# A change to a kernel

A Trainium2 kernel in raw Bass. Each change is traced through the code before it is run; then its result is given, and at the end why.

## The inputs

From the reference program:

~~~python
kernel_name = 'mk_seq_preln_d1_jaxref_r4_206d28'
~~~

The reference program's inputs, by name, type and shape:

~~~text
L0_attn_x: float32 [8, 1024, 256]
L0_attn_Wqkv: float32 [256, 768]
L0_attn_Wo: float32 [256, 256]
L0_attn_bo: float32 [256]
L0_ffn_cn_w1: float32 [256, 256]
L0_ffn_cn_b1: float32 [256]
L0_ffn_cn_w2: float32 [256, 128]
L0_ffn_cn_b2: float32 [128]
L0_ffn_cn_w3: float32 [128, 64]
L0_ffn_cn_b3: float32 [64]
L0_ffn_cn_w4: float32 [64, 1]
L0_ffn_cn_b4: float32 [1]
L0_ffn_gc_w1: float32 [256, 128]
L0_ffn_gc_b1: float32 [128]
L0_ffn_gc_w2: float32 [128, 64]
L0_ffn_gc_b2: float32 [64]
L0_ffn_gc_w3: float32 [64, 1]
L0_ffn_gc_b3: float32 [1]
L0_ffn_adaptive_range: float32 [1]
~~~

## The kernel

This version passes the check below. Parts that the changes do not touch are left out, as marked.

~~~python
import numpy as np
import concourse.bass as bass
from concourse import mybir
from contextlib import ExitStack
F32 = mybir.dt.float32
BF16 = mybir.dt.bfloat16
ALU = mybir.AluOpType
ACT = mybir.ActivationFunctionType
AX = mybir.AxisListType
B, T, C = 8, 1024, 256
H, D = 16, 16
P = 128
TB = T // P
KT = C // P
CW = 512
NC = T // CW
HG = 4
NG = H // HG
CYCLES = 3
F1, F2, F3 = 256, 128, 64
EPS = 1e-5
BASE = 0.1
NEG = -1.0e30
Q_PARTS = [0, 0, 1, 1, 0, 2]
K_PARTS = [0, 1, 0, 1, 2, 0]
ROWS = D * len(Q_PARTS)
ROWS_S = ROWS + 3
UNITS = ([(i, 0, P * (i + 1)) for i in range(4)] + [(i, 0, CW) for i in range(4, 8)]
         + [(i, 1, P * (i - 3)) for i in range(4, 8)])
STEPS = [(c, j, CW - max(0, P * (j - 4 * c))) for c in range(NC) for j in range(4 * (c + 1))]
NS = len(STEPS)
NU = len(UNITS)
AG = NU * HG
DIAG = [s for s in range(NS) if STEPS[s][1] >= 4 * STEPS[s][0]]
LAST = [max(s for s in range(NS) if STEPS[s][0] == c) for c in range(NC)]
NX = NG * NS
UNITS_Y = [12, 6, 0, 4, 4]
TURN_X = {7: 1, 19: 2, 32: 3}
XIN_X, RES_X, BO_X = 2, 4, 8
STATS_X, AGGR_X, RSTD_X, APPLY_X = 5, 9, 10, 11
TURNED_X = 15
UNIT_X, UNIT_GAP = 21, 3
RAW, COS, ROT, PART0, REM, PART1, PART2 = 2, 2, 2, 3, 4, 4, 5
LOAD_X = 37
HALF_X = dict(load=26, recip=30, spread=33, norm=38)
FFN = []
for turn in range(NC * CYCLES):
    FFN.append((turn // NC, turn % NC, 1, 0))
    if turn > 0:
        FFN.append(((turn - 1) // NC, (turn - 1) % NC, 4, 0))
    FFN += [(turn // NC, turn % NC, 1, 1), (turn // NC, turn % NC, 2, 0), (turn // NC, turn % NC, 3, 0)]
FFN.append((CYCLES - 1, NC - 1, 4, 0))
FL = len(FFN)
UNITS_F = {(1, 0): 1, (4, 0): 2, (1, 1): 2, (2, 0): 3, (3, 0): 0}
Y_AFTER = {(CYCLES - 1, 1, 3, 0): (0, 1), (CYCLES - 1, 1, 4, 0): (2, 3)}
TURN_Y = (1, 1, 1, 0)
N_Y = sum(UNITS_Y) + sum(UNITS_F[i[2:]] for i in FFN)
N_X = NG * AG - N_Y
UNITS_X = {t: min(HG, N_X - HG * t) for t in range(-(-N_X // HG))}
def rope_unit(tick, after=0):
    u, rest = divmod(tick - after - UNIT_X, UNIT_GAP)
    return u if rest == 0 and 0 <= u < 8 else None
def rope_tile(u):
    return (u // 2) % 2, u // 4, u % 2
B1, B2, B3, B4, GB1, GB2, GB3, AR, W4, GW3 = 0, 2, 3, 4, 5, 6, 7, 8, 9, 10
NCOLS = 11
def program(nc, x, wqkv, wo, bo, w1, w2, w3, gw1, gw2, cols, cos_t, sin_t, out):
    x_v = x.rearrange("b (t p) c -> b p t c", p=P)
    out_v = out.rearrange("b (t p) c -> b p t c", p=P)
    with ExitStack() as ctx:
        def sb(name, shape, dt=F32):
            return ctx.enter_context(nc.sbuf_tensor(name, shape, dt))
        def sem(name):
            return ctx.enter_context(nc.semaphore(name))
        q_dram = nc.dram_tensor("q_parts_dram", (C, 3, T), BF16, kind="Internal").ap()
        k_dram = nc.dram_tensor("k_parts_dram", (C, 3, T), BF16, kind="Internal").ap()
        o_dram = nc.dram_tensor("heads_dram", (H, 32, T), F32, kind="Internal").ap()
        r_dram = nc.dram_tensor("recip_dram", (H, T), F32, kind="Internal").ap()
# ... lines 79 to 91 left out
        sin_s = sb("sin_s", [P, T])
        ident = sb("ident", [P, P])
        sgn = sb("sgn", [P, 1])
        mask = sb("mask", [P, T])
        ones = sb("ones", [P, P])
        power = sb("power", [P, TB])
        xin = sb("xin", [P, TB, C])
        res = sb("res", [P, TB, C])
        xn = sb("xn", [P, TB, C])
        xnT = sb("xnT", [P, KT, T])
        stats = sb("stats", [P, TB, 6])
        mv = sb("mv", [P, 2, TB, 2])
        rstd = sb("rstd", [P, 2, TB])
        raw = sb("raw", [P, 2, CW])
        swp = sb("swp", [P, 2, CW])
        rot = sb("rot", [P, 2, CW])
        parts = sb("parts", [P, 2, 3, CW], BF16)
        V = sb("V", [P, TB, H, 32])
        QS = sb("QS", [ROWS_S, NG, HG, T], BF16)
        KS = sb("KS", [ROWS_S, NG, HG, T], BF16)
        mx = sb("mx", [P, 2, HG, NU])
        mt = sb("mt", [P, HG, TB])
        shf = sb("shf", [HG * TB, 2, P])
        shp = sb("shp", [HG * TB, 3, P], BF16)
        prob = sb("prob", [P, 4, 2, CW])
        osb = sb("osb", [P, 2, T])
        oT = sb("oT", [P, KT, T])
        rec = sb("rec", [P, KT, T])
        prd = rec[:].rearrange("p t (c n) -> p t c n", c=NC)
        den = sb("den", [P, 2, P])
        fT = oT
        gate = sb("gate", [P, NC, CW])
        h1 = prob[:, 0:2]
        h2 = prob[:, 2]
        h3 = prob[:, 3]
        gsum = sb("gsum", [P, KT, NC])
        gh = sb("gh", [P, 2])
        gco = sb("gco", [P, 6])
        ps = ctx.enter_context(nc.psum_tensor("ps", [P, 8, CW], F32))
# ... lines 131 to 133 left out
        x_ld = sem("x_ld")
        r_ld = sem("r_ld")
        n1_mv = sem("n1_mv")
        n1_rs = sem("n1_rs")
        n1 = sem("n1")
# ... lines 139 to 141 left out
        v_ord = sem("v_ord")
# ... lines 143 to 145 left out
        rp_rem = sem("rp_rem")
        rp_p2 = sem("rp_p2")
        rp_rot = sem("rp_rot")
        rp_p0 = sem("rp_p0")
# ... lines 150 to 160 left out
        s_free = sem("s_free")
        sel = sem("sel")
        pv = sem("pv")
# ... lines 164 to 189 left out
        def f_at(b, k, layer, c, half=0):
            return FL * b + FFN.index((k, c, layer, half)) + 1
        def per_chunk(b, k, c):
            return NC * (CYCLES * b + k) + c
        held = {}
        def hold(eng, name, s, value):
            if name not in held:
                held[name] = sem(f"held_{name}")
            eng.wait_ge(s, value)
            eng.sem_inc(held[name], 1)
        def rows(x_phase, y_phase, eng):
            x_phase(-1, True, False)
            y_phase(-1, True, False)
            with eng.Fori(0, B - 1) as i:
                x_phase(i, True, True)
                y_phase(i, True, True)
            x_phase(B - 1, False, True)
            y_phase(B - 1, False, True)
        block = ctx.enter_context(nc.Block())
        @block.sync
        def _(sp):
            for dst, src in ((wqkv_s, wqkv), (wo_s, wo), (w1_s, w1), (w2_s, w2), (gw1_s, gw1)):
                sp.dma_start(dst[:], src.rearrange("(t p) n -> p t n", p=P)).then_inc(w_ld, 16)
            for dst, src in ((w3_s, w3), (gw2_s, gw2), (col, cols), (bo_s, bo),
                             (cos_s, cos_t), (sin_s, sin_t)):
                sp.dma_start(dst[:], src).then_inc(w_ld, 16)
            def store_parts(b, u):
                which, tile, c = rope_tile(u)
                dram = (q_dram, k_dram)[which]
                sp.wait_ge(rp_p1, 8 * b + u + 1)
                sp.wait_ge(rp_p2, 8 * b + u + 1)
                sp.dma_start(dram[tile * P:(tile + 1) * P, :, c * CW:(c + 1) * CW],
                             parts[:, u % 2]).then_inc(p_st[u % 2], 16)
            def load_stack(b, g, main, bands):
                if main:
                    sp.wait_ge(pv, 4 + (NG * (b - 1) + g + 1) * 2 * NS)
                for n in range(2):
                    sp.wait_ge(p_st[n], 16 * (4 * b + 2 * (g // 2 + 1)))
                for r in bands:
                    for st, dram, part in ((KS, k_dram, K_PARTS[r]), (QS, q_dram, Q_PARTS[r])):
                        src = dram[g * HG * D:(g + 1) * HG * D, part, :]
                        sp.dma_start(st[D * r:D * (r + 1), g, :, :],
                                     src.rearrange("(j d) t -> d j t", d=D)).then_inc(stk[g], 16)
            def shift(b, g):
                sp.wait_ge(p_ord, (NG * b + g + 1) * 4)
                for m in range(3):
                    sp.dma_start(QS[ROWS + m:ROWS + m + 1, g, :, :].rearrange("o j (t q) -> o (j t) q", q=P),
                                 shp[:, m, :]).then_inc(m_st, 16)
            def store_out(b, g):
                sp.wait_ge(o_free, 1 + NC * (NG * b + g + 1))
                sp.dma_start(o_dram[g * HG:(g + 1) * HG].rearrange("j d t -> (j d) t"),
                             osb[:, g % 2, :]).then_inc(o_st[g % 2], 16)
            def load_half(b, f):
                for n in range(2):
                    sp.wait_ge(o_st[n], 16 * (2 * b + f + 1))
                heads = slice(8 * f, 8 * f + 8)
                sp.dma_start(den[64 * f:64 * f + 64, 0, :],
                             o_dram[heads, D, :].rearrange("h (t q) -> h t q", q=P)).then_inc(d_ld[f], 16)
                sp.dma_start(oT[:, f, :], o_dram[heads, 0:D, :]).then_inc(o_ld[f], 16)
            def spread(b, f):
                heads = slice(8 * f, 8 * f + 8)
                sp.wait_ge(d_rc, 2 * b + f + 1)
                sp.dma_start(r_dram[heads].rearrange("h (t q) -> h t q", q=P),
                             den[64 * f:64 * f + 64, 1, :]).then_inc(d_st[f], 16)
                sp.wait_ge(d_st[f], 16 * (b + 1))
                sp.dma_start(rec[:, f, :], r_dram[heads, :].unsqueeze(1).to_broadcast([8, D, T]))\
                    .then_inc(r_bc[f], 16)
            def x_phase(b, ahead, main):
                for t in range(NX):
                    if main:
                        if t in TURN_X:
                            shift(b, TURN_X[t])
                        if t > 1 and (t - 1) % NS == 0:
                            store_out(b, (t - 1) // NS - 1)
                        if t == HALF_X["load"]:
                            load_half(b, 0)
                        if t == HALF_X["spread"]:
                            spread(b, 0)
                    if ahead:
                        u = rope_unit(t, PART2)
                        if u is not None:
                            store_parts(b + 1, u)
                        if LOAD_X <= t < LOAD_X + 6:
                            g, third = divmod(t - LOAD_X, 3)
                            load_stack(b + 1, g, main, (2 * third, 2 * third + 1))
            def y_phase(b, ahead, main):
                if main:
                    store_out(b, NG - 1)
                    load_half(b, 1)
                    spread(b, 1)
                if ahead:
                    load_stack(b + 1, 2, main, range(len(Q_PARTS)))
                    shift(b + 1, 0)
                    load_stack(b + 1, 3, main, range(len(Q_PARTS)))
            rows(x_phase, y_phase, sp)
        @block.gpsimd
        def _(pool):
# ... lines 287 to 295 left out
            g.memset(KS[ROWS:ROWS_S], 1.0).then_inc(consts, 1)
            pool.wait_ge(consts, 8)
            g.affine_select(out=ident[:], in_=ident[:], compare_op=ALU.not_equal, fill=1.0, base=0,
                            pattern=[[-1, P]], channel_multiplier=1).then_inc(consts, 1)
            g.affine_select(out=mask[:, T - P:T], in_=mask[:, T - P:T], compare_op=ALU.is_ge, fill=NEG,
                            base=0, pattern=[[-1, P]], channel_multiplier=1).then_inc(consts, 1)
            g.affine_select(out=sgn[:], in_=sgn[:], compare_op=ALU.is_ge, fill=-1.0, base=P // 2 - 1,
                            pattern=[[0, 1]], channel_multiplier=-1).then_inc(consts, 1)
            pool.wait_ge(consts, 11)
            pool.wait_ge(w_ld, 16 * 11)
            def std(count, n, blocks, mv_ready, rs_ready):
                hold(pool, "pool", mv_ready, count + 1)
                r = rstd[:, n, blocks]
                g.tensor_scalar(r, mv[:, n, blocks, 1], EPS, None, ALU.add).then_inc(rs_ready, 1)
                pool.wait_ge(rs_ready, 2 * count + 1)
                g.tensor_tensor(r, r, power[:, blocks], ALU.pow).then_inc(rs_ready, 1)
            def rope(b, t):
                u = rope_unit(t, PART2)
                if u is not None:
                    pool.wait_ge(rp_p1, 8 * b + u + 1)
                    g.tensor_tensor(parts[:, u % 2, 2], swp[:, u % 2], parts[:, u % 2, 1],
                                    ALU.subtract).then_inc(rp_p2, 1)
                u = rope_unit(t, REM)
                if u is not None:
                    pool.wait_ge(rp_p0, 8 * b + u + 1)
                    g.tensor_tensor(swp[:, u % 2], rot[:, u % 2], parts[:, u % 2, 0], ALU.subtract)\
                        .then_inc(rp_rem, 1)
                u = rope_unit(t, COS)
                if u is not None:
                    c = rope_tile(u)[2]
                    pool.wait_ge(prep_ev, 16 * b + 4 + u + 1)
                    if u >= 2:
                        pool.wait_ge(rp_rem, 8 * b + u - 1)
                    g.tensor_tensor(rot[:, u % 2], raw[:, u % 2], cos_s[:, c * CW:(c + 1) * CW],
                                    ALU.mult).then_inc(rp_cos, 1)
            def split_shift(b, gr):
                n = NG * b + gr
                hold(pool, "pool", m_cp, n + 1)
                g.tensor_copy(shp[:, 0], shf[:, 0]).then_inc(p_ord, 1)
                pool.wait_ge(p_ord, 4 * n + 1)
                g.tensor_tensor(shf[:, 1], shf[:, 0], shp[:, 0], ALU.subtract).then_inc(p_ord, 1)
                hold(pool, "pool", p_ord, 4 * n + 2)
                g.tensor_copy(shp[:, 1], shf[:, 1]).then_inc(p_ord, 1)
                pool.wait_ge(p_ord, 4 * n + 3)
                g.tensor_tensor(shp[:, 2], shf[:, 1], shp[:, 1], ALU.subtract).then_inc(p_ord, 1)
            def x_phase(b, ahead, main):
                for t in range(NX):
                    gr, s = t // NS, t % NS
                    if main and s in DIAG:
                        for pair in range(2):
                            hold(pool, "pool", s_free, 2 * (NS * (NG * b + gr) + s) + pair + 3)
                            slot = (2 * s + pair) % 4
                            g.affine_select(out=prob[:, slot, :, 0:P], in_=prob[:, slot, :, 0:P],
                                            compare_op=ALU.is_ge, fill=0.0, base=0,
                                            pattern=[[0, 2], [1, P]], channel_multiplier=-1)\
                                .then_inc(sel, 1)
                    if main and t in TURN_X:
                        split_shift(b, TURN_X[t])
                    if main and BO_X <= t < BO_X + TB:
                        n = t - BO_X
                        pool.wait_ge(r_ld, 16 * (b + 1))
                        g.tensor_tensor(res[:, n], res[:, n], bo_s[:], ALU.add).then_inc(r_bo, 1)
                    if ahead:
                        if t == RSTD_X:
                            std(b + 1, 0, slice(0, TB), n1_mv, n1_rs)
                        rope(b + 1, t)
            def y_phase(b, ahead, main):
                if main:
                    for half in range(2):
                        std(2 * b + half, 1, slice(4 * half, 4 * half + 4), n2_mv, n2_rs)
                for k, c, layer, half in FFN:
                    if ahead and (k, c, layer, half) == TURN_Y:
                        split_shift(b + 1, 0)
                    if main and layer == 4:
                        n = per_chunk(b, k, c)
                        sl = slice(c * CW, (c + 1) * CW)
                        pool.wait_ge(f_cp, 2 * n + 1)
                        g.tensor_tensor(prd[:, 1, c], gate[:, c], fT[:, 0, sl], ALU.mult).then_inc(f_pr, 1)
                        pool.wait_ge(f_pr, n + 1)
                        pool.wait_ge(f_cp, 2 * n + 2)
                        g.tensor_tensor(fT[:, 1, sl], fT[:, 1, sl], prd[:, 1, c], ALU.subtract).then_inc(f_up1, 1)
            rows(x_phase, y_phase, pool)
        @block.scalar
        def _(act):
# ... lines 380 to 382 left out
            act.sem_inc(y_st, 16)
            def load_x(b, dst, s):
                act.dma_start(dst[:], x_v[bass.ds(b, 1)].rearrange("o p t c -> (o p) t c")).then_inc(s, 16)
            def prep_copy(b, n):
                act.wait_ge(prep_mm, 16 * b + n + 1)
                bank = ps[:, 7, :]
                if n < 4:
                    a.activation(xnT[:, n % 2, (n // 2) * CW:(n // 2 + 1) * CW], bank, ACT.Copy)\
                        .then_inc(prep_ev, 1)
                elif n < 12:
                    u = n - 4
                    if u >= 2:
                        act.wait_ge(rp_rot, 8 * b + u - 1)
                    a.activation(raw[:, u % 2], bank, ACT.Copy).then_inc(prep_ev, 1)
                else:
                    v = n - 12
                    a.activation(V[:, 2 * v:2 * v + 2, :, 0:D],
                                 bank.rearrange("p (t h d) -> p t h d", t=2, h=H), ACT.Copy)\
                        .then_inc(prep_ev, 1)
            def rope(b, t):
                u = rope_unit(t, PART0)
                if u is not None:
                    act.wait_ge(rp_rot, 8 * b + u + 1)
                    if u >= 2:
                        act.wait_ge(p_st[u % 2], 16 * (4 * b + u // 2))
                    a.activation(parts[:, u % 2, 0], rot[:, u % 2], ACT.Copy).then_inc(rp_p0, 1)
                u = rope_unit(t, PART1)
                if u is not None:
                    act.wait_ge(rp_rem, 8 * b + u + 1)
                    a.activation(parts[:, u % 2, 1], swp[:, u % 2], ACT.Copy).then_inc(rp_p1, 1)
            def negate(b, g):
                act.wait_ge(m_T, NG * b + g + 1)
                a.activation(shf[:, 0], ps[0:HG * TB, 7, 0:P], ACT.Copy, scale=-1.0).then_inc(m_cp, 1)
            def copy_out(b, g, c):
                n = NG * b + g
                act.wait_ge(pv, 4 + 2 * (NS * n + LAST[c] + 1))
                if c == 0 and g >= 2:
                    act.wait_ge(o_st[g % 2], 16 * (2 * b + 1))
                a.activation(osb[:, g % 2, c * CW:(c + 1) * CW], ps[:, 6, :], ACT.Copy).then_inc(o_free, 1)
            def x_phase(b, ahead, main):
                for t in range(NX):
                    g, s = t // NS, t % NS
                    if ahead:
                        if TURNED_X < t <= TURNED_X + 4:
                            prep_copy(b + 1, t - TURNED_X - 1)
                        u = rope_unit(t, RAW)
                        if u is not None:
                            prep_copy(b + 1, 4 + u)
                    if main:
                        w = STEPS[s][2]
                        for pair in range(2):
                            m = 2 * (NS * (NG * b + g) + s) + pair
                            act.wait_ge(s_mm, m + 1)
                            act.wait_ge(pv, m + 1)
                            a.activation(prob[:, (2 * s + pair) % 4, :, 0:w],
                                         ps[:, 2 + 2 * pair:4 + 2 * pair, 0:w], ACT.Exp,
                                         scale=float(D) ** -0.5).then_inc(s_free, 1)
                        if t > 0 and (t - 1) % NS in LAST:
                            copy_out(b, (t - 1) // NS, STEPS[(t - 1) % NS][0])
                        if t == RES_X:
                            act.wait_ge(y_st, 16 * (b + 1))
                            load_x(b, res, r_ld)
                    if ahead:
                        if t == XIN_X:
                            load_x(b + 1, xin, x_ld)
                        rope(b + 1, t)
                    if main and t in TURN_X:
                        negate(b, TURN_X[t])
            def y_phase(b, ahead, main):
                if main:
                    copy_out(b, NG - 1, NC - 1)
                if ahead:
                    for n in range(12, 16):
                        prep_copy(b + 1, n)
                def turned(c):
                    for t in range(KT):
                        act.wait_ge(t2_mm, 4 * b + 2 * c + t + 1)
                        a.activation(fT[:, t, c * CW:(c + 1) * CW], ps[:, 2 + 2 * c + t, :], ACT.Copy,
                                     accum_out=gsum[:, t, c:c + 1]).then_inc(t2_ev, 1)
                if main:
                    turned(0)
                for item in FFN:
                    k, c, layer, half = item
                    if main and item == (0, 0, 2, 0):
                        turned(1)
                    if main and item == (0, 0, 3, 0):
                        act.wait_ge(g_mm, 3 * b + 1)
                        a.activation(gh[:, 0:1], ps[:, 6, 0:1], ACT.Gelu, bias=col[:, GB1:GB1 + 1],
                                     scale=1.0 / T).then_inc(g_act, 1)
                    if main and item == (0, 1, 1, 0):
                        act.wait_ge(g_mm, 3 * b + 2)
                        a.activation(gh[0:F3, 1:2], ps[0:F3, 6, 1:2], ACT.Gelu, bias=col[0:F3, GB2:GB2 + 1])\
                            .then_inc(g_act, 1)
                    if main and item == (0, 0, 4, 0):
                        act.wait_ge(g_mm, 3 * b + 3)
                        a.activation(gco[:, 0:1], ps[:, 6, 2:3], ACT.Tanh, bias=half4[:, 1:2], scale=0.5)\
                            .then_inc(g_act, 1)
                    if main:
                        act.wait_ge(f_mm, f_at(b, k, layer, c, half))
                        rows_c = slice(F3 * c, F3 * (c + 1))
                        if layer == 1:
                            a.activation(h1[:, c, half], ps[:, 2 + 2 * c + half, :], ACT.Gelu,
                                         bias=col[:, B1 + half:B1 + half + 1]).then_inc(f_act, 1)
                        elif layer == 2:
                            a.activation(h2[:, c], ps[:, 2 + 2 * c, :], ACT.Gelu, bias=col[:, B2:B2 + 1])\
                                .then_inc(f_act, 1)
                        elif layer == 3:
                            a.activation(h3[rows_c, c], ps[rows_c, 3 + 2 * c, :], ACT.Gelu,
                                         bias=col[rows_c, B3:B3 + 1]).then_inc(f_act, 1)
                        else:
                            a.activation(gate[:, c], ps[:, 2 + 2 * c, :], ACT.Tanh, bias=half4[:, 0:1],
                                         scale=0.5).then_inc(f_act, 1)
                    if ahead and item == TURN_Y:
                        negate(b + 1, 0)
                if main:
                    act.wait_ge(y_add, 4 * (b + 2))
                    act.dma_start(out_v[bass.ds(b, 1)].rearrange("o p t c -> (o p) t c"), res[:]).then_inc(y_st, 16)
            act.wait_ge(w_ld, 16 * 11)
            act.wait_ge(wbc, 5)
            rows(x_phase, y_phase, act)
            act.wait_ge(y_st, 16 * (B + 1))
        @block.vector
        def _(dve):
            v = nc.vector
            dve.sem_inc(a_free, 2)
            dve.sem_inc(y_add, 4)
            def block_stats(b, n, src, t):
                v.bn_stats(stats[:, t, :], src[:, t, :]).then_inc(ln_st[n], 1)
            def aggregate(n, blocks, count, mv_ready):
                hold(dve, "dve", ln_st[n], count)
                for t in blocks:
                    ins = v.bn_aggr(mv[:, n, t, :], stats[:, t, :])
                ins.then_inc(mv_ready, 1)
            def apply(count, n, src, t, mv_ready, rs_ready, out_ready):
                dve.wait_ge(mv_ready, count)
                dve.wait_ge(rs_ready, 2 * count)
                v.tensor_scalar(xn[:, t], src[:, t], mv[:, n, t, 0:1], rstd[:, n, t:t + 1],
                                ALU.subtract, ALU.mult).then_inc(out_ready, 1)
            def rotate(b, t):
                u = rope_unit(t, ROT)
                if u is not None:
                    c = rope_tile(u)[2]
                    k = 2 * (8 * b + u)
                    if u >= 2:
                        hold(dve, "dve", rp_p2, 8 * b + u - 1)
                    hold(dve, "dve", prep_ev, 16 * b + 4 + u + 1)
                    v.stream_shuffle(swp[:, u % 2], raw[:, u % 2], [d ^ 1 for d in range(32)]).then_inc(v_ord, 1)
                    dve.wait_ge(v_ord, k + 1)
                    v.tensor_tensor(swp[:, u % 2], swp[:, u % 2], sin_s[:, c * CW:(c + 1) * CW], ALU.mult)\
                        .then_inc(v_ord, 1)
                    dve.wait_ge(v_ord, k + 2)
                    dve.wait_ge(rp_cos, 8 * b + u + 1)
                    v.tensor_tensor(rot[:, u % 2], rot[:, u % 2], swp[:, u % 2], ALU.add).then_inc(rp_rot, 1)
            def max_unit(b, n):
                g, n = n // AG, n % AG
                u, j = n // HG, n % HG
                i, c, w = UNITS[u]
                off = T - w if i // 4 == c else 0
                dve.wait_ge(a_mm[g % 2], n + 1)
                bank = ps[:, n % 2, 0:w]
                v.tensor_tensor_reduce(out=bank, in0=bank, in1=mask[:, off:off + w], scale=1.0,
                                       scalar=NEG, op0=ALU.add, op1=ALU.max,
                                       accum_out=mx[:, g % 2, j, u:u + 1]).then_inc(a_free, 1)
                if n == AG - 1:
                    m = mx[:, g % 2]
                    dve.wait_ge(a_free, 2 + AG * (NG * b + g + 1))
                    v.tensor_copy(mt[:, :, 0:4], m[:, :, 0:4])
                    v.tensor_tensor(mt[:, :, 4:8], m[:, :, 4:8], m[:, :, 8:12], ALU.max).then_inc(m_rdy, 1)
            def reciprocals(b, f):
                dve.wait_ge(d_ld[f], 16 * (b + 1))
                v.reciprocal(den[64 * f:64 * f + 64, 1], den[64 * f:64 * f + 64, 0]).then_inc(d_rc, 1)
            def normalize(b, f):
                dve.wait_ge(o_ld[f], 16 * (b + 1))
                dve.wait_ge(r_bc[f], 16 * (b + 1))
                v.tensor_tensor(oT[:, f], oT[:, f], rec[:, f], ALU.mult).then_inc(o_nrm, 1)
            def x_phase(b, ahead, main):
                n = N_Y
                for t in range(NX):
                    if main:
                        for _ in range(UNITS_X.get(t, 0)):
                            max_unit(b, n)
                            n += 1
                        if t == HALF_X["recip"]:
                            reciprocals(b, 0)
                        if t == HALF_X["norm"]:
                            normalize(b, 0)
                    if ahead:
                        if STATS_X <= t < STATS_X + 4:
                            dve.wait_ge(x_ld, 16 * (b + 2))
                            for q in range(2):
                                block_stats(b + 1, 0, xin, 2 * (t - STATS_X) + q)
                        if t == AGGR_X:
                            aggregate(0, range(TB), TB * (b + 2), n1_mv)
                        if APPLY_X <= t < APPLY_X + 4:
                            for q in range(2):
                                apply(b + 2, 0, xin, 2 * (t - APPLY_X) + q, n1_mv, n1_rs, n1)
                        rotate(b + 1, t)
                assert not main or n == NG * AG
            def y_phase(b, ahead, main):
                n = 0
                def units(k):
                    nonlocal n
                    for _ in range(k if ahead else 0):
                        max_unit(b + 1, n)
                        n += 1
# ... lines 588 to 592 left out
                if main:
                    normalize(b, 1)
                    for half in range(2):
                        for m in (2 * half, 2 * half + 1):
                            dve.wait_ge(r_bo, TB * (b + 1))
                            dve.wait_ge(wo_mm, 4 * b + m + 1)
                            dst = res[:, 2 * m:2 * m + 2].rearrange("p t c -> p (t c)")
# ... lines 600 to 644 left out
            for c in range(NC):
                part = slice(F3 * c, F3 * (c + 1))
                v.tensor_scalar(w4_s[part, c, :], ones[part, :], col[part, W4:W4 + 1], None, ALU.mult)\
                    .then_inc(wbc, 1)
            v.tensor_scalar(gw3_s[:], ones[0:F3, :], col[0:F3, GW3:GW3 + 1], None, ALU.mult).then_inc(wbc, 1)
            v.tensor_scalar(half4[:, 0:1], col[:, B4:B4 + 1], 0.5, None, ALU.mult).then_inc(wbc, 1)
            v.tensor_scalar(half4[:, 1:2], col[:, GB3:GB3 + 1], 0.5, None, ALU.mult).then_inc(wbc, 1)
            rows(x_phase, y_phase, dve)
        @block.tensor
        def _(pe):
            t_ = nc.tensor
            pe.sem_inc(pv, 4)
            bank7 = {}
            def mm(dst, lhsT, rhs, first, last):
                return t_.matmul(dst, lhsT, rhs, start=first, stop=last)
            def bank7_free():
                for s, value in bank7.items():
                    pe.wait_ge({"prep_ev": prep_ev, "m_cp": m_cp}[s], value)
                bank7.clear()
            def prep_bank(b, n, tiles=range(KT)):
                if tiles[0] == 0:
                    bank7_free()
                bank = ps[:, 7, :]
                if n < 4:
                    c, t = n // 2, n % 2
                    for q in range(4):
                        pe.wait_ge(n1, 8 * b + 4 * c + q + 1)
                        ins = t_.transpose(bank[:, q * P:(q + 1) * P], xn[:, 4 * c + q, t * P:(t + 1) * P],
                                           ident[:])
                elif n < 12:
                    which, tile, c = rope_tile(n - 4)
                    for t in tiles:
                        ins = mm(bank, wqkv_s[:, t, which * C + tile * P:which * C + (tile + 1) * P],
                                 xnT[:, t, c * CW:(c + 1) * CW], t == 0, t == KT - 1)
                else:
                    for q in range(2):
                        tb = 2 * (n - 12) + q
                        for t in range(KT):
                            ins = mm(bank[:, q * C:(q + 1) * C], xnT[:, t, tb * P:(tb + 1) * P],
                                     wqkv_s[:, t, 2 * C:3 * C], t == 0, t == KT - 1)
                if tiles[-1] == KT - 1:
                    ins.then_inc(prep_mm, 1)
                    bank7["prep_ev"] = 16 * b + n + 1
            def max_unit(b, n):
                g, n = n // AG, n % AG
                if n == 0:
                    pe.wait_ge(stk[g], 16 * 2 * len(Q_PARTS) * (b + 1))
                u, j = n // HG, n % HG
                i, c, w = UNITS[u]
                pe.wait_ge(a_free, AG * (NG * b + g) + n + 1)
                mm(ps[:, n % 2, 0:w], QS[0:ROWS, g, j, i * P:(i + 1) * P],
                   KS[0:ROWS, g, j, c * CW:c * CW + w], True, True).then_inc(a_mm[g % 2], 1)
            def turn_maxima(b, g):
                bank7_free()
                hold(pe, "pe", m_rdy, NG * b + g + 1)
                pe.sem_clear(a_mm[g % 2])
                t_.transpose(ps[0:HG * TB, 7, 0:P], mt[:].rearrange("p j t -> p (j t)"), ident[:]).then_inc(m_T, 1)
                bank7["m_cp"] = NG * b + g + 1
            def scores(b, g, s, pair):
                c, j, w = STEPS[s]
                if s == 0:
                    pe.wait_ge(m_st, 48 * (NG * b + g + 1))
                for h in (2 * pair, 2 * pair + 1):
                    m = 2 * (NS * (NG * b + g) + s) + h // 2
                    if h % 2 == 0:
                        pe.wait_ge(s_free, m + 1)
                    ins = mm(ps[:, 2 + h, 0:w], KS[:, g, h, j * P:(j + 1) * P],
                             QS[:, g, h, (c + 1) * CW - w:(c + 1) * CW], True, True)
                    if h % 2 == 1:
                        ins.then_inc(s_mm, 1)
            def times_v(b, g, s, pair):
                c, j, w = STEPS[s]
                for h in (2 * pair, 2 * pair + 1):
                    m = 2 * (NS * (NG * b + g) + s) + h // 2
                    if h % 2 == 0:
                        if j == 0 and h == 0:
                            pe.wait_ge(o_free, NC * (NG * b + g) + c + 1)
                        if s in DIAG:
                            pe.wait_ge(sel, 2 * (len(DIAG) * (NG * b + g) + DIAG.index(s)) + h // 2 + 1)
                        else:
                            pe.wait_ge(s_free, m + 3)
                    ins = mm(ps[32 * h:32 * h + 32, 6, CW - w:CW], V[:, j, HG * g + h, :],
                             prob[:, (2 * s + h // 2) % 4, h % 2, 0:w], j == 0, s in LAST)
                    if h % 2 == 1:
                        ins.then_inc(pv, 1)
            def x_phase(b, ahead, main):
                n = N_Y
                if main:
                    pe.wait_ge(y_add, 4 * (b + 1))
                    bank7.update(prep_ev=16 * (b + 1), m_cp=NG * b + 1)
                    bank7_free()
                for t in range(NX if main else 0):
                    for quarter in range(4):
                        pair = quarter % 2
                        if quarter == 2 and t in TURN_X:
                            turn_maxima(b, TURN_X[t])
                        if quarter < 2:
                            scores(b, t // NS, t % NS, pair)
                        elif t > 0:
                            times_v(b, (t - 1) // NS, (t - 1) % NS, pair)
                        for _ in range(quarter, UNITS_X.get(t, 0), 4):
                            max_unit(b, n)
                            n += 1
                    if ahead:
                        prepare(b, t)
                for t in range(0 if main else NX):
                    prepare(b, t)
            def prepare(b, t):
                if TURNED_X <= t < TURNED_X + 4:
                    prep_bank(b + 1, t - TURNED_X)
                for tile in range(KT):
                    u = rope_unit(t, tile)
                    if u is not None:
                        prep_bank(b + 1, 4 + u, [tile])
            def y_phase(b, ahead, main):
                n = 0
                def units(k):
                    nonlocal n
                    for _ in range(k if ahead else 0):
                        max_unit(b + 1, n)
                        n += 1
                for pair in range(2 if main else 0):
                    times_v(b, NG - 1, NS - 1, pair)
                def banks_v(m):
                    if ahead:
                        prep_bank(b + 1, 12 + m)
                banks_v(0)
                units(UNITS_Y[0])
                banks_v(1)
                units(UNITS_Y[1])
                units(UNITS_Y[2])
                if main:
                    for m in range(4):
                        for q in range(2):
                            tb = 2 * m + q
                            for t in range(KT):
                                pe.wait_ge(o_nrm, 2 * b + t + 1)
                                ins = mm(ps[:, 2 + m, q * C:(q + 1) * C], oT[:, t, tb * P:(tb + 1) * P],
                                         wo_s[:, t, :], t == 0, t == KT - 1)
                        ins.then_inc(wo_mm, 1)
                banks_v(2)
                units(UNITS_Y[3])
                banks_v(3)
                def turn_state(c):
                    pe.wait_ge(x2, 4 * (b + 1))
                    for t in range(KT):
                        for q in range(4):
                            pe.wait_ge(n2, 8 * b + 4 * c + q + 1)
                            ins = t_.transpose(ps[:, 2 + 2 * c + t, q * P:(q + 1) * P],
                                               xn[:, 4 * c + q, t * P:(t + 1) * P], ident[:])
                        ins.then_inc(t2_mm, 1)
# ... lines 796 to 854 left out
def rope_tables():
    half = D // 2
    inv = (1.0 / np.float32(10000.0) ** (np.arange(half, dtype=np.float32) / np.float32(half))).astype(np.float32)
    ang = (np.arange(T, dtype=np.float32)[None, :] * inv[:, None]).astype(np.float32)
    cos = np.repeat(np.cos(ang), 2, axis=0)
    sin = np.repeat(np.sin(ang), 2, axis=0)
    sin[0::2] = -sin[0::2]
    return (np.ascontiguousarray(np.tile(cos, (P // D, 1)), dtype=np.float32),
            np.ascontiguousarray(np.tile(sin, (P // D, 1)), dtype=np.float32))
def kernel(**inputs):
# ... lines 865 to 871 left out
    cols[:, B3] = np.tile(a[f + "cn_b3"], 2)
# ... lines 873 to 877 left out
    cols[:, W4] = np.tile(a[f + "cn_w4"][:, 0], 2)
# ... lines 879 to 887 left out
    aps = {n: nc.dram_tensor(f"in_{n}", v.shape, mybir.dt.from_np(v.dtype), kind="ExternalInput").ap()
           for n, v in arrays.items()}
    out = nc.dram_tensor("out_y", (B, T, C), F32, kind="ExternalOutput").ap()
# ... lines 891 to 894 left out
~~~

## The check

Each version is built for the chip and then run in the instruction-level simulator with its race detector on. The run must end, and the outputs must be finite and agree with the reference within bounds. A version can fail by a data race, a semaphore race, a deadlock, NaN or inf, wrong values, a read of memory that it has not written, or a refusal by the build. The simulator fills memory that was never written with NaN and refuses most reads of bytes that still belong to an earlier tile.

## Change 1, to the kernel above

~~~diff
--- before.py
+++ after.py
@@ -27,22 +27,28 @@
 ROWS_S = ROWS + 3
 UNITS = ([(i, 0, P * (i + 1)) for i in range(4)] + [(i, 0, CW) for i in range(4, 8)]
          + [(i, 1, P * (i - 3)) for i in range(4, 8)])
-STEPS = [(c, j, CW - max(0, P * (j - 4 * c))) for c in range(NC) for j in range(4 * (c + 1))]
+STEPS = []
+for chunk in range(NC):
+    STEPS += [(chunk, [(key, CW, 0)]) for key in range(4 * chunk + 1)]
+    STEPS += [(chunk, [(4 * chunk + 1, 3 * P, 0)]), (chunk, [(4 * chunk + 2, 2 * P, 0), (4 * chunk + 3, P, 2 * P)])]
 NS = len(STEPS)
 NU = len(UNITS)
+NP = 5
+LAG = 2
 AG = NU * HG
-DIAG = [s for s in range(NS) if STEPS[s][1] >= 4 * STEPS[s][0]]
+DIAG = [s for s in range(NS) if STEPS[s][1][0][0] >= 4 * STEPS[s][0]]
 LAST = [max(s for s in range(NS) if STEPS[s][0] == c) for c in range(NC)]
 NX = NG * NS
 UNITS_Y = [12, 6, 0, 4, 4]
-TURN_X = {7: 1, 19: 2, 32: 3}
-XIN_X, RES_X, BO_X = 2, 4, 8
-STATS_X, AGGR_X, RSTD_X, APPLY_X = 5, 9, 10, 11
-TURNED_X = 15
-UNIT_X, UNIT_GAP = 21, 3
-RAW, COS, ROT, PART0, REM, PART1, PART2 = 2, 2, 2, 3, 4, 4, 5
-LOAD_X = 37
-HALF_X = dict(load=26, recip=30, spread=33, norm=38)
+RATE_X = 5
+TURN_X = {6: 1, 16: 2, 26: 3}
+XIN_X, RES_X, BO_X = 0, 3, 6
+STATS_X, AGGR_X, RSTD_X, APPLY_X = 3, 7, 8, 9
+TURNED_X = 11
+UNIT_X = [17, 19, 22, 24, 27, 29, 31, 33]
+RAW, COS, SIN, ROT, PART0, REM, PART1, PART2 = 2, 2, 2, 3, 4, 5, 6, 6
+LOAD_X = 32
+HALF_X = dict(load=23, recip=27, spread=29, norm=33)
 FFN = []
 for turn in range(NC * CYCLES):
     FFN.append((turn // NC, turn % NC, 1, 0))
@@ -56,10 +62,11 @@
 TURN_Y = (1, 1, 1, 0)
 N_Y = sum(UNITS_Y) + sum(UNITS_F[i[2:]] for i in FFN)
 N_X = NG * AG - N_Y
-UNITS_X = {t: min(HG, N_X - HG * t) for t in range(-(-N_X // HG))}
+UNITS_X = {t: min(RATE_X, N_X - RATE_X * t) for t in range(-(-N_X // RATE_X))}
 def rope_unit(tick, after=0):
-    u, rest = divmod(tick - after - UNIT_X, UNIT_GAP)
-    return u if rest == 0 and 0 <= u < 8 else None
+    return UNIT_X.index(tick - after) if tick - after in UNIT_X else None
+def buffer(g, s, pair):
+    return (2 * (NS * g + s) + pair) % NP
 def rope_tile(u):
     return (u // 2) % 2, u // 4, u % 2
 B1, B2, B3, B4, GB1, GB2, GB3, AR, W4, GW3 = 0, 2, 3, 4, 5, 6, 7, 8, 9, 10
@@ -95,7 +102,6 @@
         mask = sb("mask", [P, T])
         ones = sb("ones", [P, P])
         power = sb("power", [P, TB])
-        xin = sb("xin", [P, TB, C])
         res = sb("res", [P, TB, C])
         xn = sb("xn", [P, TB, C])
         xnT = sb("xnT", [P, KT, T])
@@ -113,14 +119,14 @@
         mt = sb("mt", [P, HG, TB])
         shf = sb("shf", [HG * TB, 2, P])
         shp = sb("shp", [HG * TB, 3, P], BF16)
-        prob = sb("prob", [P, 4, 2, CW])
+        prob = sb("prob", [P, NP, 2, CW])
         osb = sb("osb", [P, 2, T])
         oT = sb("oT", [P, KT, T])
         rec = sb("rec", [P, KT, T])
         prd = rec[:].rearrange("p t (c n) -> p t c n", c=NC)
         den = sb("den", [P, 2, P])
         fT = oT
-        gate = sb("gate", [P, NC, CW])
+        gate = raw
         h1 = prob[:, 0:2]
         h2 = prob[:, 2]
         h3 = prob[:, 3]
@@ -222,7 +228,7 @@
                              parts[:, u % 2]).then_inc(p_st[u % 2], 16)
             def load_stack(b, g, main, bands):
                 if main:
-                    sp.wait_ge(pv, 4 + (NG * (b - 1) + g + 1) * 2 * NS)
+                    sp.wait_ge(pv, NP + (NG * (b - 1) + g + 1) * 2 * NS)
                 for n in range(2):
                     sp.wait_ge(p_st[n], 16 * (4 * b + 2 * (g // 2 + 1)))
                 for r in bands:
@@ -259,8 +265,8 @@
                     if main:
                         if t in TURN_X:
                             shift(b, TURN_X[t])
-                        if t > 1 and (t - 1) % NS == 0:
-                            store_out(b, (t - 1) // NS - 1)
+                        if t > LAG and (t - LAG) % NS == 0:
+                            store_out(b, (t - LAG) // NS - 1)
                         if t == HALF_X["load"]:
                             load_half(b, 0)
                         if t == HALF_X["spread"]:
@@ -315,11 +321,6 @@
                     pool.wait_ge(rp_p1, 8 * b + u + 1)
                     g.tensor_tensor(parts[:, u % 2, 2], swp[:, u % 2], parts[:, u % 2, 1],
                                     ALU.subtract).then_inc(rp_p2, 1)
-                u = rope_unit(t, REM)
-                if u is not None:
-                    pool.wait_ge(rp_p0, 8 * b + u + 1)
-                    g.tensor_tensor(swp[:, u % 2], rot[:, u % 2], parts[:, u % 2, 0], ALU.subtract)\
-                        .then_inc(rp_rem, 1)
                 u = rope_unit(t, COS)
                 if u is not None:
                     c = rope_tile(u)[2]
@@ -344,10 +345,11 @@
                     if main and s in DIAG:
                         for pair in range(2):
                             hold(pool, "pool", s_free, 2 * (NS * (NG * b + gr) + s) + pair + 3)
-                            slot = (2 * s + pair) % 4
-                            g.affine_select(out=prob[:, slot, :, 0:P], in_=prob[:, slot, :, 0:P],
-                                            compare_op=ALU.is_ge, fill=0.0, base=0,
-                                            pattern=[[0, 2], [1, P]], channel_multiplier=-1)\
+                            n = len(STEPS[s][1])
+                            block_in = prob[:, buffer(gr, s, pair)].rearrange("p h (a q) -> p h a q", a=2)
+                            block_in = block_in[:, :, 0:n, 0:P]
+                            g.affine_select(out=block_in, in_=block_in, compare_op=ALU.is_ge, fill=0.0, base=0,
+                                            pattern=[[0, 2], [0, n], [1, P]], channel_multiplier=-1)\
                                 .then_inc(sel, 1)
                     if main and t in TURN_X:
                         split_shift(b, TURN_X[t])
@@ -399,7 +401,12 @@
                     a.activation(V[:, 2 * v:2 * v + 2, :, 0:D],
                                  bank.rearrange("p (t h d) -> p t h d", t=2, h=H), ACT.Copy)\
                         .then_inc(prep_ev, 1)
-            def rope(b, t):
+            def prepare(b, t):
+                if TURNED_X < t <= TURNED_X + 4:
+                    prep_copy(b, t - TURNED_X - 1)
+                u = rope_unit(t, RAW)
+                if u is not None:
+                    prep_copy(b, 4 + u)
                 u = rope_unit(t, PART0)
                 if u is not None:
                     act.wait_ge(rp_rot, 8 * b + u + 1)
@@ -415,7 +422,7 @@
                 a.activation(shf[:, 0], ps[0:HG * TB, 7, 0:P], ACT.Copy, scale=-1.0).then_inc(m_cp, 1)
             def copy_out(b, g, c):
                 n = NG * b + g
-                act.wait_ge(pv, 4 + 2 * (NS * n + LAST[c] + 1))
+                act.wait_ge(pv, NP + 2 * (NS * n + LAST[c] + 1))
                 if c == 0 and g >= 2:
                     act.wait_ge(o_st[g % 2], 16 * (2 * b + 1))
                 a.activation(osb[:, g % 2, c * CW:(c + 1) * CW], ps[:, 6, :], ACT.Copy).then_inc(o_free, 1)
@@ -423,29 +430,25 @@
                 for t in range(NX):
                     g, s = t // NS, t % NS
                     if ahead:
-                        if TURNED_X < t <= TURNED_X + 4:
-                            prep_copy(b + 1, t - TURNED_X - 1)
-                        u = rope_unit(t, RAW)
-                        if u is not None:
-                            prep_copy(b + 1, 4 + u)
+                        prepare(b + 1, t)
                     if main:
-                        w = STEPS[s][2]
+                        w = sum(block_w for _, block_w, _ in STEPS[s][1])
                         for pair in range(2):
                             m = 2 * (NS * (NG * b + g) + s) + pair
                             act.wait_ge(s_mm, m + 1)
                             act.wait_ge(pv, m + 1)
-                            a.activation(prob[:, (2 * s + pair) % 4, :, 0:w],
+                            a.activation(prob[:, buffer(g, s, pair), :, 0:w],
                                          ps[:, 2 + 2 * pair:4 + 2 * pair, 0:w], ACT.Exp,
                                          scale=float(D) ** -0.5).then_inc(s_free, 1)
-                        if t > 0 and (t - 1) % NS in LAST:
-                            copy_out(b, (t - 1) // NS, STEPS[(t - 1) % NS][0])
+                        done = t - LAG
+                        if done >= 0 and done % NS in LAST:
+                            copy_out(b, done // NS, STEPS[done % NS][0])
                         if t == RES_X:
                             act.wait_ge(y_st, 16 * (b + 1))
                             load_x(b, res, r_ld)
                     if ahead:
                         if t == XIN_X:
-                            load_x(b + 1, xin, x_ld)
-                        rope(b + 1, t)
+                            load_x(b + 1, xn, x_ld)
                     if main and t in TURN_X:
                         negate(b, TURN_X[t])
             def y_phase(b, ahead, main):
@@ -518,19 +521,27 @@
                 dve.wait_ge(rs_ready, 2 * count)
                 v.tensor_scalar(xn[:, t], src[:, t], mv[:, n, t, 0:1], rstd[:, n, t:t + 1],
                                 ALU.subtract, ALU.mult).then_inc(out_ready, 1)
+            def remainder(b, t):
+                u = rope_unit(t, REM)
+                if u is not None:
+                    dve.wait_ge(rp_p0, 8 * b + u + 1)
+                    v.tensor_tensor(swp[:, u % 2], rot[:, u % 2], parts[:, u % 2, 0], ALU.subtract)\
+                        .then_inc(rp_rem, 1)
             def rotate(b, t):
-                u = rope_unit(t, ROT)
+                u = rope_unit(t, SIN)
                 if u is not None:
                     c = rope_tile(u)[2]
-                    k = 2 * (8 * b + u)
                     if u >= 2:
                         hold(dve, "dve", rp_p2, 8 * b + u - 1)
                     hold(dve, "dve", prep_ev, 16 * b + 4 + u + 1)
                     v.stream_shuffle(swp[:, u % 2], raw[:, u % 2], [d ^ 1 for d in range(32)]).then_inc(v_ord, 1)
-                    dve.wait_ge(v_ord, k + 1)
+                    dve.wait_ge(v_ord, 2 * (8 * b + u) + 1)
                     v.tensor_tensor(swp[:, u % 2], swp[:, u % 2], sin_s[:, c * CW:(c + 1) * CW], ALU.mult)\
                         .then_inc(v_ord, 1)
-                    dve.wait_ge(v_ord, k + 2)
+            def rotated(b, t):
+                u = rope_unit(t, ROT)
+                if u is not None:
+                    dve.wait_ge(v_ord, 2 * (8 * b + u) + 2)
                     dve.wait_ge(rp_cos, 8 * b + u + 1)
                     v.tensor_tensor(rot[:, u % 2], rot[:, u % 2], swp[:, u % 2], ALU.add).then_inc(rp_rot, 1)
             def max_unit(b, n):
@@ -558,6 +569,9 @@
             def x_phase(b, ahead, main):
                 n = N_Y
                 for t in range(NX):
+                    if ahead:
+                        rotated(b + 1, t)
+                        remainder(b + 1, t)
                     if main:
                         for _ in range(UNITS_X.get(t, 0)):
                             max_unit(b, n)
@@ -570,12 +584,12 @@
                         if STATS_X <= t < STATS_X + 4:
                             dve.wait_ge(x_ld, 16 * (b + 2))
                             for q in range(2):
-                                block_stats(b + 1, 0, xin, 2 * (t - STATS_X) + q)
+                                block_stats(b + 1, 0, xn, 2 * (t - STATS_X) + q)
                         if t == AGGR_X:
                             aggregate(0, range(TB), TB * (b + 2), n1_mv)
                         if APPLY_X <= t < APPLY_X + 4:
                             for q in range(2):
-                                apply(b + 2, 0, xin, 2 * (t - APPLY_X) + q, n1_mv, n1_rs, n1)
+                                apply(b + 2, 0, xn, 2 * (t - APPLY_X) + q, n1_mv, n1_rs, n1)
                         rotate(b + 1, t)
                 assert not main or n == NG * AG
             def y_phase(b, ahead, main):
@@ -653,7 +667,7 @@
         @block.tensor
         def _(pe):
             t_ = nc.tensor
-            pe.sem_inc(pv, 4)
+            pe.sem_inc(pv, NP)
             bank7 = {}
             def mm(dst, lhsT, rhs, first, last):
                 return t_.matmul(dst, lhsT, rhs, start=first, stop=last)
@@ -701,30 +715,33 @@
                 t_.transpose(ps[0:HG * TB, 7, 0:P], mt[:].rearrange("p j t -> p (j t)"), ident[:]).then_inc(m_T, 1)
                 bank7["m_cp"] = NG * b + g + 1
             def scores(b, g, s, pair):
-                c, j, w = STEPS[s]
+                c, blocks = STEPS[s]
                 if s == 0:
                     pe.wait_ge(m_st, 48 * (NG * b + g + 1))
                 for h in (2 * pair, 2 * pair + 1):
                     m = 2 * (NS * (NG * b + g) + s) + h // 2
                     if h % 2 == 0:
                         pe.wait_ge(s_free, m + 1)
-                    ins = mm(ps[:, 2 + h, 0:w], KS[:, g, h, j * P:(j + 1) * P],
-                             QS[:, g, h, (c + 1) * CW - w:(c + 1) * CW], True, True)
+                    for j, w, off in blocks:
+                        ins = mm(ps[:, 2 + h, off:off + w], KS[:, g, h, j * P:(j + 1) * P],
+                                 QS[:, g, h, (c + 1) * CW - w:(c + 1) * CW], True, True)
                     if h % 2 == 1:
                         ins.then_inc(s_mm, 1)
             def times_v(b, g, s, pair):
-                c, j, w = STEPS[s]
+                c, blocks = STEPS[s]
                 for h in (2 * pair, 2 * pair + 1):
                     m = 2 * (NS * (NG * b + g) + s) + h // 2
                     if h % 2 == 0:
-                        if j == 0 and h == 0:
+                        if blocks[0][0] == 0 and h == 0:
                             pe.wait_ge(o_free, NC * (NG * b + g) + c + 1)
                         if s in DIAG:
                             pe.wait_ge(sel, 2 * (len(DIAG) * (NG * b + g) + DIAG.index(s)) + h // 2 + 1)
                         else:
                             pe.wait_ge(s_free, m + 3)
-                    ins = mm(ps[32 * h:32 * h + 32, 6, CW - w:CW], V[:, j, HG * g + h, :],
-                             prob[:, (2 * s + h // 2) % 4, h % 2, 0:w], j == 0, s in LAST)
+                    for j, w, off in blocks:
+                        ins = mm(ps[32 * h:32 * h + 32, 6, CW - w:CW], V[:, j, HG * g + h, :],
+                                 prob[:, buffer(g, s, pair), h % 2, off:off + w],
+                                 j == 0, s in LAST and off > 0)
                     if h % 2 == 1:
                         ins.then_inc(pv, 1)
             def x_phase(b, ahead, main):
@@ -740,8 +757,8 @@
                             turn_maxima(b, TURN_X[t])
                         if quarter < 2:
                             scores(b, t // NS, t % NS, pair)
-                        elif t > 0:
-                            times_v(b, (t - 1) // NS, (t - 1) % NS, pair)
+                        elif t >= LAG:
+                            times_v(b, (t - LAG) // NS, (t - LAG) % NS, pair)
                         for _ in range(quarter, UNITS_X.get(t, 0), 4):
                             max_unit(b, n)
                             n += 1
@@ -763,8 +780,9 @@
                     for _ in range(k if ahead else 0):
                         max_unit(b + 1, n)
                         n += 1
-                for pair in range(2 if main else 0):
-                    times_v(b, NG - 1, NS - 1, pair)
+                for s in range(NS - LAG, NS if main else 0):
+                    for pair in range(2):
+                        times_v(b, NG - 1, s, pair)
                 def banks_v(m):
                     if ahead:
                         prep_bank(b + 1, 12 + m)
~~~

### Trace

1. The hunks in order.
 - STEPS becomes (chunk, [(key, width, offset)]). NS goes from 12 to 10 and NX to 40, with NP=5 and LAG=2. DIAG, RATE_X, the tick constants, UNIT_X (now a list), rope_unit and buffer() change.
 - SBUF: `xin` is removed, `prob` has 5 slots, and `gate = raw`.
 - SP: pv base NP, and store_out at t = 12, 22, 32.
 - Pool: the remainder subtract is removed and affine_select covers 1 or 2 blocks.
 - ACT: prepare() merges prep copies and rope, exp width and slot change, copy_out is at t-2, and x loads into `xn` at t=0.
 - DVE: remainder() and rotated() run at the top of the tick, with stats and apply in place on `xn`.
 - PE: pv starts at 5, scores and times_v loop over blocks, the lag is 2, and y drains two steps.

2. STEPS. Chunk 0 gives [0,512,0], [1,384,0], [(2,256,0),(3,128,256)]. Chunk 1 gives keys 0..4 at 512, then 5 at 384, then (6,256,0),(7,128,256). So NS=10, DIAG=[0,1,2,7,8,9] and LAST=[2,9]. Exp widths are 512, 384 and 384, and the packed step writes columns 0:256 and 256:384, so exp reads no unwritten column. Every causal pair is covered once.

3. Do two `start=True` scores matmuls in one bank spoil each other? The Trainium skill's PSUM page says first_mm clears bits and not data. Neither block accumulates, so the first block's data stays. In times_v, only key 0 starts (w=512) and later keys accumulate over the right-hand columns. The two packed blocks accumulate with `j == 0` false. `s in LAST and off > 0` marks the last one. Values hold.

4. Mask. `"p h (a q) -> p h a q", a=2` gives q=256. Slice `0:n, 0:P` hits offsets 0 and 256, the diagonal blocks of both keys. Pattern [[0,2],[0,n],[1,P]] with multiplier -1 keeps query >= key and matches the shape [P,2,n,128]. The operand is SBUF on Pool, three free dims. At n=1 only 0:128 is touched.

5. Slots. Is `(2*(NS*g+s)+pair) % 5` continuous over rows? A row has 80 pairs and 80%5=0, so it is. Exp m waits `pv >= m+1`; pv is 5+k after k pairs, so times_v m-5 is finished, the same slot. Masks finish before it, since times_v waits `sel`.

6. Can the lag deadlock? Exp 2t needs pair 2t-5 (step t-3), issued at PE tick t-1. Exp 2t+1 needs 2t-4, step t-2 pair 0, issued at tick t after scores(t,1). Of the exps, those scores need only exp 2t-1. No cycle. At t=39 exp 79 needs pair 74 of step 37, which is in tick 39. The y phase drains s=8 and 9, and copy_out(3,1) waits 5+80(b+1), the total. Closed by counts.

7. Bank 6: copy_out runs at t=4, 11, 14, 21, 24, 31, 34 and in y, 8 per row. The next chunk's key 0 waits `o_free >= NC*n+c+1` one PE tick later; ACT reaches the copy after exps(t), which need times_v(t-2,0) only. store_out at 12, 22, 32 follows copies at 11, 21, 31. load_half at 23 follows stores 0 and 1. osb reuse at 24 and 34 waits o_st.

8. Maxima. N_Y=26+48=74 and N_X=118, so ticks 0..23 carry 5 units each with 3 in the last. PE's `range(quarter, 5, 4)` also gives 5. Group 1 ends at tick 4, group 2 at 13, group 3 at 23; turns are at 6, 16, 26. Does the clear of a_mm[1] at tick 6 race group 3's waits at tick 14? DVE must first pass group 2 units issued after tick 6, so it is ordered. The `mt` rewrite at tick 13 has the same edge. Group 2's clear at 16 precedes most group 3 units, which DVE consumes before y. The m_st waits at PE ticks 10, 20, 30 each precede the next turn, so shf/shp reuse and m_st counts are ordered.

9. Bank 7. Transposes are at 11..14 with copies at 12..15. Unit pairs are 17/18, 19/20, 22/23, 24/25, 27/28, 29/30, 31/32, 33/34. Turns at 16 and 26 fall inside no pair. At 26, bank7_free waits unit 3's copy at ACT's start of tick 26. Then prepare(27) waits m_cp from the end of ACT tick 26. No cycle.

10. Rope on two buffers. For unit 6 (31): raw, cos, sin at 33, rotated at 34, part0 at 35, remainder at 36, part1 and part2 at 37.
 - swp: SIN(6) at the end of DVE tick 33 waits rp_p2(4), which Pool makes at tick 33. That needs rp_p1(4), ACT tick 33, which needs remainder(4), DVE tick 32. Closed. Unit 7 at 35 is alike with unit 5.
 - rot: COS(6) at 33 waits rp_rem(4), which also implies part0(4) was read.
 - raw: copy(6) at 33 waits rp_rot(4) at DVE tick 30.
 - parts: PART0(6) at ACT 35 waits store 4, SP 33. PART0(7) at 37 waits store 5, SP 35.
 - ACT has PART1(1) at tick 25, before PART0(2) at 26. PART0(2) needs rotated(2), whose sin at DVE 24 needs rp_p2(0), Pool 23. Not circular.
 - The last stage is 33+6=39 < 40, so no unit is lost.
 - v_ord: rotated(u) waits 2(8b+u)+2 before rotate(u+1) is issued.

11. Remainder on DVE writes swp after rotated read it. The rp_rot → PART0 → rp_p0 wait stands between, a real completion wait. All SBUF inputs start at partition 0.

12. `xn` as landing buffer. Does the DMA at tick 0 overwrite xn still read? ACT waited all four t2_mm, so PE's transposes are done, and `y_add >= 4*(b+2)` at the end of y covers earlier DVE work. In row 0 prep_mm covers the transposes. DVE reads after x_ld. Stats run at 3..6, aggregation at 7, rstd at 8, apply at 9..12. Apply waits mv_ready, so stats have read xn. In-place apply uses identical addresses, so the two-port warning about shifted overlap does not bite. PE reads blocks 0-3 from 11 and 4-7 from 13, through n1 waits.

13. `gate = raw`: both are [P,2,512] F32. ACT writes gate in y after PART0(7) waited rp_rot(8), which follows shuffle and cos. raw is next written at tick 19. Pool's gate read ends before its second op (`f_pr` wait), which signals f_up1. The consumer of f_up1 before y_add is in the omitted y_phase lines; ACT waits y_add before leaving y. V copies in y do not touch raw.

14. Loads of stacks. Units 0..3 are stored by SP tick 30 and load starts at 32. Groups 0 and 1 wait pv with base 5, so their last reads are over. Group 1's times_v ends at tick 21. h1..h3 use slots 0..3 after copy_out saw all pv, and the next exp waits s_mm behind the FFN matmuls. SBUF shrinks.

15. Weighing: no fault found. The riskiest new accesses are xn reused for the x load, closed by `act.wait_ge(t2_mm, ...)`, and the tight swp reuse of units 6 and 7, closed by `hold(dve, "dve", rp_p2, 8 * b + u - 1)`. The residue is the omitted y_phase lines. The forecast is a pass.

Verdict before the run: it passes the check (chance of passing: 88 in 100).

### Result

The version passed the check.

## Why change 1 passed

A near version failed with a data race:

~~~text
RaceCondition: Single-core race (core 0)
WRITE(prob) without proper synchronization with prior op WRITE(prob) which is Pool instruction #58, but this WRITE is only synchronized with Pool instructions through #51.
Prior Instruction I-632 :  PL TensorScalarAffineSelect out=[dt.float32@prob_set:[[6144, 128], [256, 4], [1, 128]]] in=[R[Pool_zero], dt.float32@prob_set:[[6144, 128], [256, 4], [1, 128]]] base=0 pattern=[[0, 2], [0, 2], [1, 128]] channel_multiplier=-1 compare_op=AluOpType.is_ge fill_value=nan  update:S[sel]++1
[cut]
~~~

From that version to this one:

~~~diff
--- before.py
+++ after.py
@@ -34,5 +34,5 @@
 NS = len(STEPS)
 NU = len(UNITS)
-NP = 6
+NP = 5
 LAG = 2
 AG = NU * HG
@@ -66,4 +66,6 @@
 def rope_unit(tick, after=0):
     return UNIT_X.index(tick - after) if tick - after in UNIT_X else None
+def buffer(g, s, pair):
+    return (2 * (NS * g + s) + pair) % NP
 def rope_tile(u):
     return (u // 2) % 2, u // 4, u % 2
@@ -345,5 +347,5 @@
                             hold(pool, "pool", s_free, 2 * (NS * (NG * b + gr) + s) + pair + 3)
                             n = len(STEPS[s][1])
-                            block_in = prob[:, (2 * s + pair) % NP].rearrange("p h (a q) -> p h a q", a=2)
+                            block_in = prob[:, buffer(gr, s, pair)].rearrange("p h (a q) -> p h a q", a=2)
                             block_in = block_in[:, :, 0:n, 0:P]
                             g.affine_select(out=block_in, in_=block_in, compare_op=ALU.is_ge, fill=0.0, base=0,
@@ -436,5 +438,5 @@
                             act.wait_ge(s_mm, m + 1)
                             act.wait_ge(pv, m + 1)
-                            a.activation(prob[:, (2 * s + pair) % NP, :, 0:w],
+                            a.activation(prob[:, buffer(g, s, pair), :, 0:w],
                                          ps[:, 2 + 2 * pair:4 + 2 * pair, 0:w], ACT.Exp,
                                          scale=float(D) ** -0.5).then_inc(s_free, 1)
@@ -739,5 +741,5 @@
                     for j, w, off in blocks:
                         ins = mm(ps[32 * h:32 * h + 32, 6, CW - w:CW], V[:, j, HG * g + h, :],
-                                 prob[:, (2 * s + h // 2) % NP, h % 2, off:off + w],
+                                 prob[:, buffer(g, s, pair), h % 2, off:off + w],
                                  j == 0, s in LAST and off > 0)
                     if h % 2 == 1:
~~~

The easiest place to break was reuse of a `prob` slot across head groups. Before exp m, ACT waits `pv >= m+1`. With `pe.sem_inc(pv, NP)` as the base, that proves only that pairs up to m-NP are consumed. The slot must therefore last have held pair m-NP or an older one; this rule comes from the code.

Here `buffer` returns `(2 * (NS * g + s) + pair) % NP`. It counts on through the groups, and a row's 80 pairs are a multiple of 5, so every slot is exactly 5 pairs old. PE's own wait on `sel` puts the mask before that `pv`.

The near version had `NP = 6` and `(2 * s + pair) % NP`. A group has 20 pairs and 20 % 6 = 2, so group 1 restarts at slot 0. Exp 20's `pv` wait then covers only pairs up to 14, while slot 0 still belongs to pair 18, the packed step 9. The same holds for pairs 21 and 19 in slot 1.

The message shows a two-block `TensorScalarAffineSelect` as the prior write, at partition stride 6144 = 6*2*512. The later WRITE is likely ACT's exp; the message does not name it. With `NP = 5` the old formula gives the same slots, since 20 % 5 = 0, so the new count alone would do by arithmetic (not run).

On a chip. No chip run of this version is shown, and a pass in the simulator leaves that open.

The trace in hindsight. The forecast was right. Step 5 decided it: slots continuous, `80%5=0`, exp m behind pair m-5, and masks ahead of `pv` through `sel`. It tested the row boundary explicitly and took the group boundary from `buffer`; step 15 did not rank this reuse among the riskiest. Step 13 left the consumer of `f_up1` to omitted y_phase lines. The pass settles that doubt for the simulator only, and likewise the tight swp reuse.

To carry over. When a ring of buffers changes its depth or its steps per group, check that the slot index runs on across each loop boundary, or that the pairs per group are a multiple of the depth, because a wait on a running count protects only the pair exactly one depth back and older.
